# A change to a kernel

A Trainium2 kernel in raw Bass. Each change is traced through the code before it is run; then its result is given, and at the end why.

## The inputs

The reference program's inputs, by name, type and shape:

~~~text
L0_attn_x: float32 [2, 1024, 512]
L0_attn_Wq: float32 [512, 512]
L0_attn_Wk: float32 [512, 512]
L0_attn_Wv: float32 [512, 512]
L0_attn_Wg: float32 [512, 512]
L0_attn_Wo: float32 [512, 512]
L0_attn_gamma: float32 [512]
L0_attn_beta: float32 [512]
L0_ffn_base_w: float32 [512, 512]
L0_ffn_base_b: float32 [512]
L0_ffn_router_w: float32 [8, 512]
L0_ffn_router_b: float32 [8]
L0_ffn_lora_A: float32 [8, 512, 16]
L0_ffn_lora_B: float32 [8, 16, 512]
L1_attn_Wq: float32 [512, 512]
L1_attn_Wk: float32 [512, 512]
L1_attn_Wv: float32 [512, 512]
L1_attn_Wo: float32 [512, 512]
L1_attn_Wbeta: float32 [512, 16]
L1_attn_ln_w: float32 [16, 32]
L1_attn_ln_b: float32 [16, 32]
L1_attn_Wg1: float32 [512, 32]
L1_attn_Wg2: float32 [32, 512]
L1_attn_norm_w: float32 [512]
L1_ffn_gate_weight: float32 [16, 512]
L1_ffn_e_score_correction_bias: float32 [16]
L1_ffn_gate_proj: float32 [16, 352, 512]
L1_ffn_up_proj: float32 [16, 352, 512]
L1_ffn_down_proj: float32 [16, 512, 352]
L1_ffn_shared_gate_w: float32 [704, 512]
L1_ffn_shared_up_w: float32 [704, 512]
L1_ffn_shared_down_w: float32 [512, 704]
~~~

## The kernel

This version passes the check below. Parts that the changes do not touch are left out, as marked.

~~~python
from contextlib import ExitStack
import numpy as np
import concourse.bass as bass
from concourse import mybir
ALU = mybir.AluOpType
ACT = mybir.ActivationFunctionType
F32 = mybir.dt.float32
F32R = mybir.dt.float32r
U32 = mybir.dt.uint32
AX = mybir.AxisListType.X
P = 128
B, L, D, H = 2, 1024, 512, 16
DH = D // H
KC = D // P
NT = L // P
HG = P // DH
SUB = 32
NSUB = P // SUB
EXPERTS, RANK = 8, 16
FULL_RATE = 256
TTT = 16
NCH = P // TTT
MOE_E, MOE_I, MOE_G, TOP = 16, 352, 4, 6
NS = 2
SLOTS = 2 * P
# ... lines 26 to 30 left out
class Counter:
    def __init__(self, nc, name, per):
        self.sem, self.per = nc.alloc_semaphore(name=name), per
    def now(self, i):
        return i * self.per + self.per
    def last(self, i):
        return i * self.per
    def part(self, i, k):
        return i * self.per + k
class Phase:
    def __init__(self, nc, name):
        self.nc, self.name, self.counters, self.stack = nc, name, [], ExitStack()
    def counter(self, name, per=1):
        s = Counter(self.nc, f"{self.name}_{name}", per)
        self.counters.append(s)
        return s
    def counters_of_two(self, name, per=1):
        return [self.counter(f"{name}{b}", per) for b in range(2)]
    def sb(self, name, shape, dt=F32):
        return self.stack.enter_context(self.nc.sbuf_tensor(f"{self.name}_{name}", shape, dt))
    def sb2(self, name, shape, dt=F32):
        return [self.sb(f"{name}{b}", shape, dt) for b in range(2)]
# ... lines 53 to 56 left out
        self.nc.clear_and_free_semaphores([s.sem for s in self.counters])
# ... lines 58 to 63 left out
        last = pe.matmul(out, hi(c), wlo(c), start=False, stop=stop and c == n - 1, skip_group_check=True)
# ... lines 65 to 98 left out
class Norm:
# ... lines 100 to 113 left out
    def guesses(self, nc, act, i):
        act.wait_ge(self.var.sem, self.var.now(i))
        nc.scalar.activation(self.w[:, 1:2], self.w[:, 0:1], ACT.Ln).then_inc(self.log.sem, 1)
        act.wait_ge(self.log.sem, self.log.now(i))
        nc.scalar.activation(self.w[:, 2:3], self.w[:, 1:2], ACT.Exp, scale=-0.5).then_inc(self.guess.sem, 1)
# ... lines 119 to 129 left out
class Chain:
    def __init__(self, nc, name):
        self.sem, self.count = nc.alloc_semaphore(name=name), 0
    def step(self, eng, ins):
        self.count += 1
        ins.then_inc(self.sem, 1)
        eng.wait_ge(self.sem, self.count)
class RowNorm:
# ... lines 138 to 148 left out
    def guesses(self, act, n):
        act.wait_ge(self.var, n + 1)
        self.log.step(act, self.nc.scalar.activation(self.w[:, 1:2], self.w[:, 0:1], ACT.Ln))
        self.nc.scalar.activation(self.w[:, 2:3], self.w[:, 1:2], ACT.Exp, scale=-0.5).then_inc(self.guess, 1)
# ... lines 153 to 160 left out
def gated_recurrence(nc, K, bank, a):
    top = ExitStack()
# ... lines 163 to 168 left out
    ph = Phase(nc, "gla")
# ... lines 170 to 185 left out
    r, x1 = ph.sb("r", [P, D]), ph.sb2("x1", [P, D])
    ny, nx = RowNorm(nc, ph, "gla_ny", 1e-5), RowNorm(nc, ph, "gla_nx", 1e-5)
# ... lines 188 to 196 left out
    def rows(name, n):
        return a[name][n * P:(n + 1) * P, :]
    with nc.Block() as block:
        @block.sync
        def _(sp):
# ... lines 202 to 213 left out
            def store(n):
                sp.wait_ge(s["x1"], n + 1)
                sp.dma_start(rows("x1", n), x1[n % 2][:]).then_inc(x1_out[n % 2], 16)
# ... lines 217 to 250 left out
                nc.gpsimd.tensor_tensor(xt[n % 2][:], xt[n % 2][:], shift[:], ALU.add).then_inc(s["xb"], 1)
# ... lines 252 to 254 left out
        def _(act):
# ... lines 256 to 271 left out
            def gate(n):
# ... lines 273 to 297 left out
            def turned(n):
                act.wait_ge(s["QTp"], n + 1)
                if n:
                    act.wait_ge(s["y"], n)
                nc.scalar.copy(QT[:].rearrange(flat), PJ[2][:]).then_inc(s["QT"], 1)
                act.wait_ge(s["KTp"], n + 1)
                nc.scalar.copy(KT[:].rearrange(flat), PJ[3][:]).then_inc(s["KT"], 1)
# ... lines 305 to 349 left out
        def _(dve):
# ... lines 351 to 365 left out
                nc.vector.tensor_tensor(xTl[n % 2][:], xT[n % 2][:], xTh[n % 2][:].bitcast(F32), ALU.subtract).then_inc(s["xl"], 1)
            def gate(n):
# ... lines 368 to 450 left out
        def _(pe):
            def project(n, m):
                name, made = (("Wg", "z"), ("Wv", "v"), ("Wq", "q"), ("Wk", "k"))[m]
# ... lines 454 to 481 left out
            def turn(n):
                pe.wait_ge(s["Qr"], n + 1)
                for src, dst, made in ((Qr, PJ[2], "QTp"), (Kr, PJ[3], "KTp")):
                    for c in range(KC):
                        last = pe.transpose(dst[:, c * P:(c + 1) * P], src[:, c * P:(c + 1) * P], ident[:])
                    last.then_inc(s[made], 1)
# ... lines 488 to 532 left out
            pe.wait_ge(s["xl"], 1)
# ... lines 534 to 536 left out
            for n in range(N + 1):
# ... lines 538 to 540 left out
                if more:
                    pe.wait_ge(s["xl"], n + 2)
# ... lines 543 to 550 left out
                if n < N:
                    key_values(n)
                    turn(n)
# ... lines 554 to 557 left out
                if more:
                    pe.wait_ge(s["QT"], n + 1)
                    project(n + 1, 2)
                if n < N:
                    scores(n)
                if more:
                    project(n + 1, 3)
                if n < N:
                    outputs(n)
    nc.clear_and_free_semaphores([*s.values(), *w_in, *xT_in, *xt_in, *x1_out, az_done.sem, *ny.semaphores(), *nx.semaphores()])
    ph.end()
    top.close()
def by_chunk(t):
    return t.rearrange("p (g j d) -> p g j d", g=KC, j=HG)
def heads_of(t):
    return t.rearrange("p (h d) -> p h d", h=H)
def lora_and_projections(nc, K, bank, a):
    top = ExitStack()
    wide = {"base": D, "Wq3": D, "Wk3": D, "Wv3": D, "AR": FULL_RATE, "BG": H + DH}
    wh = {n: top.enter_context(nc.sbuf_tensor(f"ffn_{n}_hi", [P, KC, w], F32R)) for n, w in wide.items()}
    wl = {n: top.enter_context(nc.sbuf_tensor(f"ffn_{n}_lo", [P, KC, w], F32R)) for n, w in wide.items()}
    lbh = top.enter_context(nc.sbuf_tensor("ffn_loraB_hi", [P, D], F32R))
    lbl = top.enter_context(nc.sbuf_tensor("ffn_loraB_lo", [P, D], F32R))
# ... lines 581 to 592 stand in the diff
    idx, idf = ph.sb2("idx", [P, 8], U32), ph.sb2("idf", [P, 8])
    mask, ex, tot, neg = ph.sb2("mask", [P, EXPERTS]), ph.sb2("ex", [P, EXPERTS]), ph.sb2("tot", [P, 2]), ph.sb2("neg", [P, 1])
    mid, mh, ml = ph.sb2("mid", [P, P]), ph.sb2("mh", [P, P], F32R), ph.sb2("ml", [P, P], F32R)
    x2 = ph.sb2("x2", [P, D])
    q3, kn, sq, sg = ph.sb2("q3", [P, D]), ph.sb2("kn", [P, D]), ph.sb2("sq", [P, D]), ph.sb2("sg", [P, D])
    qe, one = ph.sb2("qe", [P, D]), ph.sb("one", [P, 1])
    kw = ph.sb2("kw", [P, 6, H])
    te = ph.sb2("te", [P, HG, KC, DH + 1])
    w_all, b_all, tm = ph.sb("w_all", [P, D]), ph.sb("b_all", [P, D]), ph.sb2("tm", [P, HG, KC])
    g1, g1T = ph.sb2("g1", [P, DH]), ph.sb2("g1T", [DH, P])
    qT, kT = ph.sb2("qT", [P, NCH, KC, HG, TTT]), ph.sb2("kT", [P, NCH, KC, HG, TTT])
    kk, own = ph.sb2("kk", [P, D]), ph.sb("own", [P, HG])
    def spread(dst, src):
        for j in range(HG):
            last = nc.scalar.activation(dst[:, :, :, j].rearrange("p n g t -> p g n t"), src[:].rearrange("p (g n t) -> p g n t", g=KC, t=TTT),
# ... lines 608 to 661 stand in the diff
            nc.gpsimd.memset(one[:], 1.0).then_inc(ones_made.sem, 1)
# ... lines 663 to 675 stand in the diff
                pool.wait_ge(s["te"][b].sem, s["te"][b].now(i))
                body = te[b][:, :, :, 0:DH]
                nc.gpsimd.tensor_tensor(body, b_all[:].rearrange("p (j g d) -> p j g d", j=HG, g=KC), body, ALU.subtract).then_inc(s["tb"][b].sem, 1)
                pool.wait_ge(s["tb"][b].sem, s["tb"][b].now(i))
                nc.gpsimd.tensor_tensor(body, body, w_all[:].rearrange("p (j g d) -> p j g d", j=HG, g=KC), ALU.mult).then_inc(s["tw"][b].sem, 1)
            def centred(b, i):
                pool.wait_ge(s["tm"][b].sem, s["tm"][b].now(i))
                body = te[b][:, :, :, 0:DH]
                nc.gpsimd.tensor_tensor(body, body, tm[b][:].unsqueeze(3).to_broadcast([P, HG, KC, DH]), ALU.subtract).then_inc(s["tc"][b].sem, 1)
            def goal(b, i):
# ... lines 686 to 696 stand in the diff
            act.wait_ge(ones_made.sem, ones_made.now(1))
            nc.scalar.preload_act_table_set("natural_log_exp_and_others")
            def lead_x1(b, i):
                act.wait_ge(s["x1T"][b].sem, s["x1T"][b].now(i))
                act.wait_ge(s["ffn"][b].sem, s["ffn"][b].last(i))
                nc.scalar.copy(x1h[b][:].rearrange("p c t -> p (c t)"), bk[b][3][:]).then_inc(s["x1h"][b].sem, 1)
            def soft(b, i):
                act.wait_ge(s["neg"][b].sem, s["neg"][b].now(i))
                nc.scalar.activation(ex[b][:], lg[b][:], ACT.Exp, bias=neg[b][:, 0:1]).then_inc(s["ex"][b].sem, 1)
            def lead_mid(b, i):
                act.wait_ge(s["midT"][b].sem, s["midT"][b].now(i))
# ... lines 708 to 719 stand in the diff
                act.wait_ge(s["kn1"][b].sem, s["kn1"][b].now(i))
                nc.scalar.activation(kw[b][:, 1], kw[b][:, 0], ACT.Ln).then_inc(s["kn2"][b].sem, 1)
                act.wait_ge(s["kn2"][b].sem, s["kn2"][b].now(i))
                nc.scalar.activation(kw[b][:, 2], kw[b][:, 1], ACT.Exp, scale=-0.5).then_inc(s["kn3"][b].sem, 1)
            def sigmoid(b, i, dst, src, e, log, made):
                nc.scalar.activation(dst[:], src, ACT.Exp, scale=-1.0).then_inc(s[e][b].sem, 1)
                act.wait_ge(s[e][b].sem, s[e][b].now(i))
                nc.scalar.activation(dst[:], dst[:], ACT.Ln, bias=one[:, 0:1]).then_inc(s[log][b].sem, 1)
                act.wait_ge(s[log][b].sem, s[log][b].now(i))
                nc.scalar.activation(dst[:], dst[:], ACT.Exp, scale=-1.0).then_inc(s[made][b].sem, 1)
            def gate_inputs(b, i):
                act.wait_ge(s["q"][b].sem, s["q"][b].now(i))
                act.wait_ge(s["q3"][b].sem, s["q3"][b].last(i))
                sigmoid(b, i, qe[b], bk[b][2][:], "q_e", "q_l", "qe")
            def gate_features(b, i):
                act.wait_ge(s["g1Tp"][b].sem, s["g1Tp"][b].now(i))
                nc.scalar.copy(g1T[b][:], bk[b][1][0:DH, FULL_RATE:FULL_RATE + P]).then_inc(s["g1T"][b].sem, 1)
            def keys_turned(b, i):
                act.wait_ge(s["stored"][b].sem, s["stored"][b].last(i))
                act.wait_ge(s["kTp"][b].sem, s["kTp"][b].now(i))
                spread(kT[b], bk[b][1]).then_inc(s["kT"][b].sem, 1)
                act.wait_ge(s["kn"][b].sem, s["kn"][b].now(i))
                nc.scalar.copy(kk[b][:].rearrange("p (j g d) -> p g j d", j=HG, d=DH), by_chunk(kn[b][:])).then_inc(s["kk"][b].sem, 1)
            def gate_out(b, i):
                act.wait_ge(s["gt"][b].sem, s["gt"][b].now(i))
                act.wait_ge(s["stored"][b].sem, s["stored"][b].last(i))
                sigmoid(b, i, sg[b], bk[b][0][:], "sg_e", "sg_l", "sg")
            def queries_turned(b, i):
                act.wait_ge(s["qTp"][b].sem, s["qTp"][b].now(i))
                act.wait_ge(s["stored"][b].sem, s["stored"][b].last(i))
# ... lines 750 to 756 stand in the diff
                    gate_out(*before)
                if front:
                    soft(*front)
# ... lines 760 to 780 stand in the diff
            def trail_x1(b, i):
                dve.wait_ge(s["x1h"][b].sem, s["x1h"][b].now(i))
                nc.vector.tensor_tensor(x1l[b][:].rearrange("p c t -> p (c t)"), bk[b][3][:],
                                        x1h[b][:].bitcast(F32).rearrange("p c t -> p (c t)"), ALU.subtract).then_inc(s["x1l"][b].sem, 1)
            def step(name, b, i, ins):
                ins.then_inc(s[name][b].sem, 1)
# ... lines 787 to 805 stand in the diff
            def trail_mid(b, i):
                dve.wait_ge(s["mh"][b].sem, s["mh"][b].now(i))
                nc.vector.tensor_tensor(ml[b][:], bk[b][3][:, 0:P], mh[b][:].bitcast(F32), ALU.subtract).then_inc(s["ml"][b].sem, 1)
# ... lines 809 to 815 stand in the diff
                nx[b].newton(nc, dve, i)
                nx[b].apply(nc, x2[b][:], x2[b][:]).then_inc(s["x2"][b].sem, 1)
            def trail_x2(b, i):
                dve.wait_ge(s["x2h"][b].sem, s["x2h"][b].now(i))
                nc.vector.tensor_tensor(xl[b][:].rearrange("p c t -> p (c t)"), bk[b][0][:],
# ... lines 821 to 879 stand in the diff
            def times(out, hi, lo, name, stop=True):
                return exact3(pe, out, lambda c: hi[:, c, :], lambda c: lo[:, c, :],
# ... lines 882 to 888 stand in the diff
            def rates(b, i):
                pe.wait_ge(s["x1l"][b].sem, s["x1l"][b].now(i))
                pe.wait_ge(s["kT"][b].sem, s["kT"][b].last(i))
                times(bk[b][1][:, 0:FULL_RATE], x1h[b], x1l[b], "AR").then_inc(s["lm"][b].sem, 1)
            def base(b, i):
                pe.wait_ge(s["qT"][b].sem, s["qT"][b].last(i))
                times(bk[b][2][:], x1h[b], x1l[b], "base", stop=False)
            def lora_lead(b, i):
                pe.wait_ge(s["mid"][b].sem, s["mid"][b].now(i))
                pe.transpose(bk[b][3][:, 0:P], mid[b][:], ident[:]).then_inc(s["midT"][b].sem, 1)
            def lora(b, i):
                pe.wait_ge(s["ml"][b].sem, s["ml"][b].now(i))
                exact3(pe, bk[b][2][:], lambda c: mh[b][:], lambda c: ml[b][:], lambda c: lbh[:], lambda c: lbl[:],
                       start=False, n=1).then_inc(s["ffn"][b].sem, 1)
            def gates_and_keys(b, i):
                pe.wait_ge(s["x2l"][b].sem, s["x2l"][b].now(i))
                times(bk[b][1][:, 0:H + DH], xh[b], xl[b], "BG").then_inc(s["bg"][b].sem, 1)
                times(bk[b][3][:], xh[b], xl[b], "Wk3").then_inc(s["k"][b].sem, 1)
            def turn_gate(b, i):
                pe.wait_ge(s["g1"][b].sem, s["g1"][b].now(i))
                pe.wait_ge(s["eta_e"][b].sem, s["eta_e"][b].now(i))
                pe.transpose(bk[b][1][0:DH, FULL_RATE:FULL_RATE + P], g1[b][:], ident[:]).then_inc(s["g1Tp"][b].sem, 1)
            def turn_keys(b, i):
                pe.wait_ge(s["g1T"][b].sem, s["g1T"][b].now(i))
                turn(b, i, kn[b], bk[b][1], "kn", "kTp")
            def gate_out(b, i):
                pe.wait_ge(s["te"][b].sem, s["te"][b].now(i))
# ... lines 916 to 947 stand in the diff
    ST, NI = NCH, NT
    STEPS, HALF = ST * NI, ST // 2
    ph = Phase(nc, "ttt")
    bS, bQ, bA, bC = bank[0:4]
    bH = bank[4:6]
    G = KC
    R64 = HG * TTT
    tri, seq = ph.sb("tri", [P, R64]), ph.sb("seq", [P, 2])
    w_row, w2 = ph.sb("w_row", [P, G, DH]), ph.sb("w2", [P, G, DH])
    zero = ph.sb("zero", [P, 2 * P])
    KQ = ph.sb2("KQ", [P, 2, B, ST, G, R64])
    kk = ph.sb2("kk", [P, ST, G, HG, DH])
    te = ph.sb2("te", [P, ST, G, DH + 1])
    qh = ph.sb2("qh", [P, ST, G, DH])
    S = ph.sb("S", [P, G, B, DH])
    am, cross = ph.sb("am", [P, G, R64]), ph.sb("cross", [P, G, R64])
    u, ub = ph.sb("u", [P, G, DH]), ph.sb("ub", [P, G, B, DH])
    c1, c2, c3, c4, c5, c6 = (ph.sb(f"c{k}", [P, G, DH]) for k in range(6))
    eps, m, re = ph.sb("eps", [P, 1]), ph.sb("m", [P, 6, G]), ph.sb("re", [P, G])
    s = {n: nc.alloc_semaphore(name=f"ttt_{n}") for n in (
        "consts", "zero", "eps", "w2", "s0", "S", "KH", "KS", "QS", "A", "KK", "cross", "sq", "s2", "sd", "xw", "r1", "v1", "rs", "re",
        "t", "hat", "gw", "p", "r2", "q", "v2", "u", "ub", "am", "SU", "AU", "qh")}
    cleared, in_KQ, in_te, qh_out = ([nc.alloc_semaphore(name=f"ttt_{n}{f}") for f in range(2)] for n in ("cleared", "in_KQ", "in_te", "qh_out"))
    def place(n):
        return n // ST % 2, n % ST
    def keys(n, g, b):
        f, r = place(n)
        return KQ[f][:, 0, b, r, g]
    def queries(n, g, b):
        f, r = place(n)
        return KQ[f][:, 1, b, r, g]
    def rows(name, i):
        return a[name][i * B * P:(i + 1) * B * P, :]
    with nc.Block() as block:
        @block.sync
        def _(sp):
            for t, src in ((tri, K["tri"]), (seq, K["seq"]), (w_row, a["ln_w"])):
                sp.dma_start(t[:] if len(t.shape) < 3 else t[:].rearrange("p g d -> p (g d)"), src).then_inc(s["consts"], 16)
            def load(i):
                f = i % 2
                if i >= 2:
                    sp.wait_ge(s["QS"], ST * (i - 1))
                    sp.wait_ge(s["KK"], ST * (i - 1))
                for k, name in enumerate(("ks", "qs")):
                    for b in range(B):
                        dst = KQ[f][:, k, b].rearrange("p n g t -> p (n g t)")
                        sp.dma_start(dst, rows(name, i)[b * P:(b + 1) * P, :]).then_inc(in_KQ[f], 16)
                sp.wait_ge(cleared[f], 1)
                if i >= 2:
                    sp.wait_ge(s["u"], ST * (i - 1))
                    sp.wait_ge(s["SU"], ST * (i - 1))
                for b in range(B):
                    keys_src = a["kk"][(i * B + b) * R64:(i * B + b + 1) * R64, :].rearrange("(j t) (n d) -> j t n d", j=HG, d=DH)
                    goal_src = rows("te", i)[b * P:(b + 1) * P, :].rearrange("(n t) (j e) -> j t n e", t=TTT, j=HG)
                    for j in range(HG):
                        r = slice(b * R64 + j * TTT, b * R64 + (j + 1) * TTT)
                        sp.dma_start(te[f][r].rearrange("t n g e -> t n (g e)"), goal_src[j]).then_inc(in_te[f], 16)
                        sp.dma_start(kk[f][r, :, :, j].rearrange("t n g d -> t (n g) d"), keys_src[j]).then_inc(in_te[f], 16)
            def store(i):
                sp.wait_ge(s["qh"], ST * (i + 1))
                for b in range(B):
                    dst = rows("qh", i)[b * P:(b + 1) * P, :].rearrange("(n t) (j e) -> j t n e", t=TTT, j=HG)
                    for j in range(HG):
                        r = slice(b * R64 + j * TTT, b * R64 + (j + 1) * TTT)
                        sp.dma_start(dst[j], qh[i % 2][r].rearrange("t n g e -> t n (g e)")).then_inc(qh_out[i % 2], 16)
            load(0)
            load(1)
            for i in range(NI):
                store(i)
                if i + 2 < NI:
                    load(i + 2)
# ... lines 1019 to 1021 left out
        def _(pool):
            nc.gpsimd.memset(zero[:], 0.0).then_inc(s["zero"], 1)
            nc.gpsimd.memset(kk[0][:], 0.0).then_inc(cleared[0], 1)
            nc.gpsimd.memset(kk[1][:], 0.0).then_inc(cleared[1], 1)
        @block.scalar
        def _(act):
            nc.scalar.preload_act_table_set("sqrt_and_others")
            def deviation(n):
# ... lines 1030 to 1032 left out
                nc.scalar.activation(c2[:].rearrange("p g e -> p (g e)"), bH[n % 2][:, 0:P], ACT.Square).then_inc(s["sq"], 1)
# ... lines 1034 to 1046 left out
            for n in range(STEPS):
                f, r = place(n)
# ... lines 1049 to 1059 left out
        def _(dve):
# ... lines 1061 to 1066 left out
            for n in range(STEPS):
                f, r = place(n)
# ... lines 1069 to 1175 left out
def attention_output(nc, K, bank, a, acc, xh, xl):
    N = B * NT
    ph = Phase(nc, "out")
    wf, wh, wl = ph.sb("w_raw", [P, KC, D]), ph.sb("w_hi", [P, KC, D], F32R), ph.sb("w_lo", [P, KC, D], F32R)
    tb, ob, xb = bank[0:2], bank[2:5], bank[5:7]
# ... lines 1181 to 1183 left out
    LOADS = 4
    qh, q3, sg, x2 = ([ph.sb(f"{n}{k}", [P, D]) for k in range(LOADS)] for n in ("qh", "q3", "sg", "x2"))
    sq, so, xc, wg, qg = (ph.sb2(n, [P, D]) for n in ("sq", "so", "xc", "wg", "qg"))
# ... lines 1187 to 1194 left out
    stored = nc.alloc_semaphore(name="out_stored")
    def rows(name, n):
        return a[name][n * P:(n + 1) * P, :]
# ... lines 1198 to 1203 left out
    with nc.Block() as block:
        @block.sync
        def _(sp):
            def load(n):
                if n >= LOADS:
                    sp.wait_ge(s["og"], n - LOADS + 1)
                for t, name in ((qh, "qh"), (sg, "sg"), (q3, "q3")):
                    sp.dma_start(t[n % LOADS][:], rows(name, n)).then_inc(rows_in[n % LOADS], 16)
# ... lines 1212 to 1303 left out
        def _(dve):
            def step(name, n, ins):
                ins.then_inc(s[name], 1)
                dve.wait_ge(s[name], n + 1)
# ... lines 1308 to 1406 left out
class Routing:
    def __init__(self, nc, ph, dve, bank, w6, slot6, expert_row):
# ... lines 1409 to 1412 left out
        self.order, self.token = ph.sb("order", [P, EXPERTS]), ph.sb("token", [P, 1])
# ... lines 1414 to 1418 left out
        self.tot, self.inv = ph.sb("tot", [P, N]), ph.sb("inv", [P, N])
        self.each, self.slot = ph.sb("each", [P, N, MOE_E]), ph.sb("slot", [P, N, MOE_E])
        self.load, self.taken, self.base = ph.sb("load", [P, MOE_E]), ph.sb("taken", [P, MOE_E]), ph.sb("base", [P, MOE_E])
        self.slot_f, self.of_tile, self.row = ph.sb("slot_f", [P, N, TOP]), ph.sb("of_tile", [P, TILES]), ph.sb("row", [P, TILES])
        self.scored, self.chain, self.chosen, self.counted, self.counts_read, self.placed = (
            nc.alloc_semaphore(name=f"route_{n}") for n in ("scored", "chain", "chosen", "counted", "counts_read", "placed"))
# ... lines 1425 to 1445 left out
    def equal_before(self, vals, m, lower):
        shape, a1 = [P, B * NT, m, m], self.view(self.c1, B * NT, m * m)
# ... lines 1448 to 1450 left out
    def larger(self, vals, m):
        half = B * NT // 2
        shape, a1, a2 = [P, half, m, m], self.view(self.c1, B * NT, m * m), self.view(self.c2, half, m * m)
# ... lines 1454 to 1488 left out
    def earlier_tiles(self):
        nc, N = self.nc, B * NT
        self.dve.wait_ge(self.counts_read, 2)
        shape, low = [P, N, MOE_E, N], self.low16[:].rearrange("p (n m) -> p n m", n=N)
# ... lines 1493 to 1512 left out
    def slots_of_tokens(self):
        nc, shape = self.nc, [P, B * NT, TOP, MOE_E]
# ... lines 1515 to 1520 left out
    def weights_of_tokens(self):
        nc, shape = self.nc, [P, B * NT, TOP, MOE_E]
# ... lines 1523 to 1538 left out
def shared_experts(nc, K, bank, a, acc, w6, slot6, x_row, y_row, expert_row, xh, xl):
    N, NB = B * NT, 4
    TB = N * P // NB
    ph = Phase(nc, "moe")
# ... lines 1543 to 1548 left out
    before, ones = ph.sb("before", [P, P]), ph.sb("ones", [P, P])
# ... lines 1550 to 1554 left out
    gate_in, consts, freed, lead, trail, logits_made, logits_out, logits_turned, given, listed, turned, rows_made = (
        nc.alloc_semaphore(name=f"slots_{n}") for n in
# ... lines 1557 to 1726 left out
def routed_experts(nc, K, bank, a, x_row, y_row, expert_row):
    ph = Phase(nc, "routed")
# ... lines 1729 to 1732 left out
    x, xh, xl = ph.sb2("x", [P, 2, D]), ph.sb2("xh", [P, KC, SLOTS], F32R), ph.sb2("xl", [P, KC, SLOTS], F32R)
# ... lines 1734 to 1743 left out
    asked, consts, zeroed = (nc.alloc_semaphore(name=f"routed_{n}") for n in ("asked", "consts", "zeroed"))
    with nc.Block() as block:
# ... lines 1746 to 1771 left out
                    pool.wait_ge(s["rows"].sem, s["rows"].part(i, r + 1))
# ... lines 1773 to 1797 left out
            act.wait_ge(s["turned"].sem, s["turned"].part(1, 1))
            turned_lead(0, s["xh"].sem)
# ... lines 1800 to 1815 left out
                    act.wait_ge(s["turned"].sem, s["turned"].part(i, r + 2))
                    turned_lead(q, s["xh"].sem)
# ... lines 1818 to 1842 left out
            dve.wait_ge(s["xh"].sem, s["xh"].part(1, 1))
            turned_trail(0, s["xl"].sem)
# ... lines 1845 to 1847 left out
                    dve.wait_ge(s["turned"].sem, s["turned"].part(i, r + 1))
# ... lines 1849 to 1853 left out
                    nc.vector.tensor_copy(wi[r][:], expert_row[:, bass.ds(i * 2 + r, 1)]).then_inc(s["rows"].sem, 1)
# ... lines 1855 to 1867 left out
                    dve.wait_ge(s["xh"].sem, s["xh"].part(i, r + 2))
                    turned_trail(q, s["xl"].sem)
        @block.tensor
        def _(pe):
            def turn(q):
                for c in range(KC):
                    for h in range(2):
                        o = (c % 2) * SLOTS + h * P
                        last = pe.transpose(t_bank[c // 2][:, o:o + P], x[q][:, h, c * P:(c + 1) * P], ident[:])
                last.then_inc(s["turned"].sem, 1)
# ... lines 1878 to 1885 left out
                    pe.wait_ge(s["xl"].sem, s["xl"].part(i, r + 1))
# ... lines 1887 to 1905 left out
def last_stage(nc, a, acc, w6):
    N = B * NT
    ph = Phase(nc, "last")
# ... lines 1909 to 1911 left out
    added, stats, aggr, root, negated, centred, inv, done, stored = (
        nc.alloc_semaphore(name=f"last_{n}") for n in ("added", "stats", "aggr", "root", "negated", "centred", "inv", "done", "stored"))
    y_in = [nc.alloc_semaphore(name=f"last_y_in{k}") for k in range(4)]
    with nc.Block() as block:
        @block.sync
        def _(sp):
            rows = a["y"].rearrange("(n p j) d -> n p (j d)", p=P, j=TOP)
# ... lines 1919 to 1974 left out
def shape_constants():
    N = B * NT
    tok = np.arange(P)
    sub, mid = tok // SUB, (tok // SUB) * SUB + SUB // 2 - 1
    src, dst = tok[:, None], tok[None, :]
# ... lines 1980 to 2045 left out
def build(nc, a, out):
# ... lines 2047 to 2050 left out
    a["kk"] = nc.dram_tensor("mid_kk", (B * NT * HG * TTT, NCH * P), F32).ap()
# ... lines 2052 to 2054 left out
    with ExitStack() as ctx:
        bank = [ctx.enter_context(nc.psum_tensor(f"bank{k}", [P, D], F32)) for k in range(8)]
# ... lines 2057 to 2059 left out
        top, columns = ExitStack(), ExitStack()
# ... lines 2061 to 2067 left out
        xh = columns.enter_context(nc.sbuf_tensor("cols_hi", [P, KC, N], F32R))
        xl = columns.enter_context(nc.sbuf_tensor("cols_lo", [P, KC, N], F32R))
# ... lines 2070 to 2085 left out
~~~

## The check

Each version is built for the chip and then run in the instruction-level simulator with its race detector on. The run must end, and the outputs must be finite and agree with the reference within bounds. A version can fail by a data race, a semaphore race, a deadlock, NaN or inf, wrong values, a read of memory that it has not written, or a refusal by the build. The simulator fills memory that was never written with NaN and refuses most reads of bytes that still belong to an earlier tile.

## Change 1, to the kernel above

~~~diff
--- before.py
+++ after.py
@@ -581,12 +581,13 @@
     load_split(nc, "ffn_w", [(a[n], wh[n][:].rearrange("p c n -> p (c n)"), wl[n][:].rearrange("p c n -> p (c n)"))
                              for n in wide] + [(a["loraB"], lbh[:], lbl[:])])
     ph = Phase(nc, "ffn")
+    LOADS = 4
     bk = [bank[0:4], bank[4:8]]
     ident = ph.sb("ident", [P, P])
     base_b, router_b = ph.sb("base_b", [P, D]), ph.sb("router_b", [P, EXPERTS])
     order = ph.sb("order", [P, EXPERTS])
     wg2 = ph.sb("wg2", [DH, D])
-    x1, xb = ph.sb2("x1", [P, D]), ph.sb2("xb", [P, D])
+    x1, xb = [ph.sb(f"x1{k}", [P, D]) for k in range(LOADS)], ph.sb2("xb", [P, D])
     x1h, x1l = ph.sb2("x1h", [P, KC, P], F32R), ph.sb2("x1l", [P, KC, P], F32R)
     xh, xl = ph.sb2("xh", [P, KC, P], F32R), ph.sb2("xl", [P, KC, P], F32R)
     lg, top8 = ph.sb2("lg", [P, EXPERTS]), ph.sb2("top8", [P, 8])
@@ -608,54 +609,71 @@
                                         ACT.Copy, scale=own[:, j:j + 1])
         return last
     s = {}
-    for n, per in [("x1_in", 16), ("xb", 1), ("x1T", 1), ("x1h", 1), ("x1l", 1), ("lm", 1), ("lg", 1), ("top", 1),
-                   ("idx", 1), ("idf", 1), ("m1", 1), ("mask", 1), ("neg", 1), ("ex", 1), ("em", 1), ("tot", 1), ("inv", 1),
-                   ("gate", 1), ("mid", 1), ("midT", 1), ("mh", 1), ("ml", 1), ("ffn", 1), ("r", 1), ("x2", 1),
+    for n, per in [("xb", 1), ("x1T", 1), ("x1h", 1), ("x1l", 1), ("lm", 1),
+                   ("neg", 1), ("ex", 1), ("mid", 1), ("midT", 1), ("mh", 1), ("ml", 1), ("ffn", 1), ("r", 1), ("x2", 1),
                    ("x2T", 1), ("x2h", 1), ("x2l", 1), ("bg", 1), ("q", 1), ("k", 1), ("v", 1), ("q3", 1), ("eta", 1),
-                   ("sq", 1), ("ss", 1), ("kn1", 1), ("kn2", 1), ("kn3", 1), ("kn4", 1), ("m1b", 1), ("m2b", 1), ("kr", 1), ("kn", 1), ("te", 1), ("tb", 1), ("tw", 1), ("ts", 1), ("tm", 1), ("tc", 1),
+                   ("sq", 1), ("kn1", 1), ("kn2", 1), ("kn3", 1), ("kn", 1), ("te", 1), ("tb", 1), ("tw", 1), ("tm", 1), ("tc", 1),
                    ("eta2", 1), ("qTp", 1), ("kTp", 1), ("qT", 1), ("kT", 1), ("g1", 1), ("g1Tp", 1), ("g1T", 1), ("gt", 1), ("sg", 1),
-                   ("eta_e", 1), ("eta_1", 1), ("qe", 1), ("q_e", 1), ("q_l", 1), ("sg_e", 1), ("sg_l", 1),
-                   ("kk", 1), ("stored", 16 * 10)]:
+                   ("eta_e", 1), ("qe", 1), ("q_e", 1), ("q_l", 1), ("sg_e", 1), ("sg_l", 1),
+                   ("kk", 1), ("x2_out", 16), ("te_out", 16), ("stored", 16 * 8)]:
         s[n] = ph.counters_of_two(n, per)
     nx = [Norm(ph, "nx", b, 1e-5) for b in range(2)]
     consts = ph.counter("consts", 16 * 8)
+    x1_in = [ph.counter(f"x1_in{k}", 16) for k in range(LOADS)]
     TILE_ORDER = [(b, i) for i in range(1, NT + 1) for b in (1, 0)]
-    HALVES = list(zip([*TILE_ORDER, None], [None, *TILE_ORDER], [None, None, *TILE_ORDER]))
+    ORDER = list(zip([*TILE_ORDER, None, None], [None, *TILE_ORDER, None], [None, None, *TILE_ORDER]))
     ones_made = ph.counter("ones", 1)
+    links = Chain(nc, "ffn_links")
     with nc.Block() as block:
         def rows(name, i, b):
             return a[name][bass.ds((i * 2 + (b - 2)) * P, P), :]
+        def place(b, i):
+            n = 2 * i - 1 - b
+            return n % LOADS, n // LOADS + 1
+        def x1_landed(eng, b, i):
+            k, turn = place(b, i)
+            eng.wait_ge(x1_in[k].sem, x1_in[k].now(turn))
+            return x1[k]
         @block.sync
         def _(sp):
             for t, src in ((ident, K["ident"]), (base_b, a["base_b"]), (router_b, a["router_b"]), (order, K["order"]),
                            (wg2, a["Wg2"]), (w_all, a["w_all"]), (b_all, a["b_all"]), (own, K["own"])):
                 sp.dma_start(t[:], src).then_inc(consts.sem, 16)
             def load(b, i):
-                sp.wait_ge(s["x1T"][b].sem, s["x1T"][b].last(i))
-                sp.wait_ge(s["xb"][b].sem, s["xb"][b].last(i))
-                sp.dma_start(x1[b][:], rows("x1", i, b)).then_inc(s["x1_in"][b].sem, 16)
-            def store(b, i):
-                for made, buf, name in (("x2", x2, "x2"), ("q3", q3, "q3"), ("kT", kT, "ks"), ("qT", qT, "qs")):
-                    sp.wait_ge(s[made][b].sem, s[made][b].now(i))
-                    src = buf[b][:] if len(buf[b].shape) == 2 else buf[b][:].rearrange("p n g j t -> p (n g j t)")
-                    sp.dma_start(rows(name, i, b), src).then_inc(s["stored"][b].sem, 16)
+                k, _ = place(b, i)
+                if i > LOADS // 2:
+                    sp.wait_ge(s["x1T"][b].sem, s["x1T"][b].now(i - LOADS // 2))
+                    sp.wait_ge(s["xb"][b].sem, s["xb"][b].now(i - LOADS // 2))
+                sp.dma_start(x1[k][:], rows("x1", i, b)).then_inc(x1_in[k].sem, 16)
+            def store(b, i, made, buf, name, out="stored"):
+                sp.wait_ge(s[made][b].sem, s[made][b].now(i))
+                src = buf[b][:] if len(buf[b].shape) == 2 else buf[b][:].rearrange("p n g j t -> p (n g j t)")
+                sp.dma_start(rows(name, i, b), src).then_inc(s[out][b].sem, 16)
+            def store_keys(b, i):
+                store(b, i, "kT", kT, "ks")
                 sp.wait_ge(s["kk"][b].sem, s["kk"][b].now(i))
                 by_step = a["kk"][bass.ds((i * 2 + (b - 2)) * HG * TTT, HG * TTT), :].rearrange("(j t) (n e) -> j n t e", j=HG, n=NCH)
                 for j in range(HG):
                     sp.dma_start(by_step[j], kk[b][:, j * P:(j + 1) * P]).then_inc(s["stored"][b].sem, 16)
+            def store_goals(b, i):
                 sp.wait_ge(s["tc"][b].sem, s["tc"][b].now(i))
                 sp.wait_ge(s["eta2"][b].sem, s["eta2"][b].now(i))
-                sp.dma_start(rows("te", i, b), te[b][:].rearrange("p j g d -> p (j g d)")).then_inc(s["stored"][b].sem, 16)
-                sp.wait_ge(s["sg"][b].sem, s["sg"][b].now(i))
-                sp.dma_start(rows("sg", i, b), sg[b][:]).then_inc(s["stored"][b].sem, 16)
-            load(1, 1)
-            load(0, 1)
+                sp.dma_start(rows("te", i, b), te[b][:].rearrange("p j g d -> p (j g d)")).then_inc(s["te_out"][b].sem, 16)
+            for i in range(1, LOADS // 2 + 1):
+                for b in (1, 0):
+                    load(b, i)
             for b, i in TILE_ORDER:
-                if i < NT:
-                    load(b, i + 1)
-                store(b, i)
+                if i + LOADS // 2 <= NT:
+                    load(b, i + LOADS // 2)
+                store(b, i, "x2", x2, "x2", "x2_out")
+                store_keys(b, i)
+                store(b, i, "q3", q3, "q3")
+                store(b, i, "sg", sg, "sg")
+                store(b, i, "qT", qT, "qs")
+                store_goals(b, i)
             for b in range(2):
-                sp.wait_ge(s["stored"][b].sem, s["stored"][b].now(NT))
+                for out in ("x2_out", "te_out", "stored"):
+                    sp.wait_ge(s[out][b].sem, s[out][b].now(NT))
         @block.gpsimd
         def _(pool):
             ph.credit(pool)
@@ -663,13 +681,13 @@
             pool.wait_ge(ones_made.sem, ones_made.now(1))
             pool.wait_ge(consts.sem, consts.now(1))
             def with_bias(b, i):
-                pool.wait_ge(s["x1_in"][b].sem, s["x1_in"][b].now(i))
+                loaded = x1_landed(pool, b, i)
                 pool.wait_ge(s["r"][b].sem, s["r"][b].last(i))
-                nc.gpsimd.tensor_tensor(xb[b][:], x1[b][:], base_b[:], ALU.add).then_inc(s["xb"][b].sem, 1)
+                nc.gpsimd.tensor_tensor(xb[b][:], loaded[:], base_b[:], ALU.add).then_inc(s["xb"][b].sem, 1)
             def rates(b, i):
                 pool.wait_ge(s["eta"][b].sem, s["eta"][b].now(i))
                 sig = kw[b][:, 5].rearrange("p (g j) -> p g j", g=KC)
-                pool.wait_ge(s["stored"][b].sem, s["stored"][b].last(i))
+                pool.wait_ge(s["te_out"][b].sem, s["te_out"][b].last(i))
                 nc.gpsimd.tensor_tensor(te[b][:, :, :, DH].rearrange("p j g -> p g j"), sig, sig,
                                         ALU.add).then_inc(s["eta2"][b].sem, 1)
             def goals(b, i):
@@ -686,11 +704,11 @@
                 goals(b, i)
                 rates(b, i)
                 centred(b, i)
-            for front, back, _ in HALVES:
+            for front, _, before in ORDER:
                 if front:
                     with_bias(*front)
-                if back:
-                    goal(*back)
+                if before:
+                    goal(*before)
         @block.scalar
         def _(act):
             act.wait_ge(consts.sem, consts.now(1))
@@ -708,12 +726,14 @@
                 nc.scalar.copy(mh[b][:], bk[b][3][:, 0:P]).then_inc(s["mh"][b].sem, 1)
             def lead_x2(b, i):
                 act.wait_ge(s["x2T"][b].sem, s["x2T"][b].now(i))
-                act.wait_ge(s["q"][b].sem, s["q"][b].last(i))
+                act.wait_ge(s["v"][b].sem, s["v"][b].last(i))
                 nc.scalar.copy(xh[b][:].rearrange("p c t -> p (c t)"), bk[b][0][:]).then_inc(s["x2h"][b].sem, 1)
-            def keys_squared(b, i):
+            def features_and_rates(b, i):
                 act.wait_ge(s["bg"][b].sem, s["bg"][b].now(i))
                 nc.scalar.copy(g1[b][:], bk[b][1][:, H:H + DH]).then_inc(s["g1"][b].sem, 1)
+                act.wait_ge(s["eta2"][b].sem, s["eta2"][b].last(i))
                 nc.scalar.activation(kw[b][:, 5], bk[b][1][:, 0:H], ACT.Exp, scale=-1.0).then_inc(s["eta_e"][b].sem, 1)
+            def keys_squared(b, i):
                 act.wait_ge(s["k"][b].sem, s["k"][b].now(i))
                 nc.scalar.activation(sq[b][:], bk[b][3][:], ACT.Square).then_inc(s["sq"][b].sem, 1)
             def keys_root(b, i):
@@ -750,7 +770,7 @@
                 spread(qT[b], bk[b][2]).then_inc(s["qT"][b].sem, 1)
             lead_x1(1, 1)
             lead_x1(0, 1)
-            for front, back, before in HALVES:
+            for front, back, before in ORDER:
                 if back:
                     lead_x2(*back)
                 if before:
@@ -760,21 +780,20 @@
                 if before:
                     queries_turned(*before)
                 if back:
-                    keys_squared(*back)
-                    keys_root(*back)
+                    features_and_rates(*back)
                 if front:
                     lead_mid(*front)
                 if back:
+                    keys_squared(*back)
+                    keys_root(*back)
                     gate_features(*back)
+                if front:
+                    nx[front[0]].guesses(nc, act, front[1])
+                if back:
                     if back[1] < NT:
                         lead_x1(back[0], back[1] + 1)
                     keys_turned(*back)
-                if front:
-                    nx[front[0]].guesses(nc, act, front[1])
-                if back:
                     gate_inputs(*back)
-            gate_out(*TILE_ORDER[-1])
-            queries_turned(*TILE_ORDER[-1])
         @block.vector
         def _(dve):
             dve.wait_ge(consts.sem, consts.now(1))
@@ -787,19 +806,19 @@
                 dve.wait_ge(s[name][b].sem, s[name][b].now(i))
             def route(b, i):
                 dve.wait_ge(s["lm"][b].sem, s["lm"][b].now(i))
-                step("lg", b, i, nc.vector.tensor_tensor(lg[b][:], bk[b][1][:, P:P + EXPERTS], router_b[:], ALU.add))
+                links.step(dve, nc.vector.tensor_tensor(lg[b][:], bk[b][1][:, P:P + EXPERTS], router_b[:], ALU.add))
                 nc.vector.memset(neg[b][:], 0.0)
-                step("top", b, i, nc.vector.max(top8[b][:], lg[b][:]))
+                links.step(dve, nc.vector.max(top8[b][:], lg[b][:]))
                 nc.vector.tensor_scalar(neg[b][:], top8[b][:, 0:1], -1.0, None, ALU.mult).then_inc(s["neg"][b].sem, 1)
-                step("idx", b, i, nc.vector.max_index(idx[b][:], top8[b][:], lg[b][:]))
-                step("idf", b, i, nc.vector.tensor_copy(idf[b][:], idx[b][:]))
-                step("m1", b, i, nc.vector.tensor_scalar(mask[b][:], order[:], idf[b][:, 0:1], None, ALU.is_equal))
-                step("mask", b, i, nc.vector.scalar_tensor_tensor(mask[b][:], order[:], idf[b][:, 1:2], mask[b][:], ALU.is_equal, ALU.add))
+                links.step(dve, nc.vector.max_index(idx[b][:], top8[b][:], lg[b][:]))
+                links.step(dve, nc.vector.tensor_copy(idf[b][:], idx[b][:]))
+                links.step(dve, nc.vector.tensor_scalar(mask[b][:], order[:], idf[b][:, 0:1], None, ALU.is_equal))
+                links.step(dve, nc.vector.scalar_tensor_tensor(mask[b][:], order[:], idf[b][:, 1:2], mask[b][:], ALU.is_equal, ALU.add))
                 dve.wait_ge(s["ex"][b].sem, s["ex"][b].now(i))
-                step("em", b, i, nc.vector.tensor_tensor(ex[b][:], ex[b][:], mask[b][:], ALU.mult))
-                step("tot", b, i, nc.vector.tensor_reduce(tot[b][:, 0:1], ex[b][:], AX, ALU.add))
-                step("inv", b, i, nc.vector.reciprocal(tot[b][:, 1:2], tot[b][:, 0:1]))
-                step("gate", b, i, nc.vector.tensor_scalar(ex[b][:], ex[b][:], tot[b][:, 1:2], 2.0, ALU.mult, ALU.mult))
+                links.step(dve, nc.vector.tensor_tensor(ex[b][:], ex[b][:], mask[b][:], ALU.mult))
+                links.step(dve, nc.vector.tensor_reduce(tot[b][:, 0:1], ex[b][:], AX, ALU.add))
+                links.step(dve, nc.vector.reciprocal(tot[b][:, 1:2], tot[b][:, 0:1]))
+                links.step(dve, nc.vector.tensor_scalar(ex[b][:], ex[b][:], tot[b][:, 1:2], 2.0, ALU.mult, ALU.mult))
                 nc.vector.tensor_tensor(mid[b][:].rearrange("p (e r) -> p e r", e=EXPERTS),
                                         bk[b][1][:, 0:P].rearrange("p (e r) -> p e r", e=EXPERTS),
                                         ex[b][:].unsqueeze(2).to_broadcast([P, EXPERTS, RANK]), ALU.mult).then_inc(s["mid"][b].sem, 1)
@@ -809,7 +828,7 @@
             def norm_stats(b, i):
                 dve.wait_ge(s["ffn"][b].sem, s["ffn"][b].now(i))
                 dve.wait_ge(s["xb"][b].sem, s["xb"][b].now(i))
-                dve.wait_ge(s["stored"][b].sem, s["stored"][b].last(i))
+                dve.wait_ge(s["x2_out"][b].sem, s["x2_out"][b].last(i))
                 step("r", b, i, nc.vector.tensor_tensor(x2[b][:], bk[b][2][:], xb[b][:], ALU.add))
                 nx[b].stats(nc, dve, i, x2[b][:])
             def norm_apply(b, i):
@@ -821,59 +840,64 @@
                                         xh[b][:].bitcast(F32).rearrange("p c t -> p (c t)"), ALU.subtract).then_inc(s["x2l"][b].sem, 1)
             def keys(b, i):
                 dve.wait_ge(s["sq"][b].sem, s["sq"][b].now(i))
-                step("ss", b, i, nc.vector.tensor_reduce(kw[b][:, 0], heads_of(sq[b][:]), AX, ALU.add))
+                links.step(dve, nc.vector.tensor_reduce(kw[b][:, 0], heads_of(sq[b][:]), AX, ALU.add))
                 nc.vector.tensor_scalar(kw[b][:, 0], kw[b][:, 0], 1e-6, None, ALU.add).then_inc(s["kn1"][b].sem, 1)
                 dve.wait_ge(s["kn3"][b].sem, s["kn3"][b].now(i))
-                step("kn4", b, i, nc.vector.tensor_tensor(kw[b][:, 3], kw[b][:, 2], kw[b][:, 2], ALU.mult))
-                step("m1b", b, i, nc.vector.tensor_tensor(kw[b][:, 3], kw[b][:, 3], kw[b][:, 0], ALU.mult))
-                step("m2b", b, i, nc.vector.tensor_scalar(kw[b][:, 3], kw[b][:, 3], -0.5, 1.5, ALU.mult, ALU.add))
-                step("kr", b, i, nc.vector.tensor_tensor(kw[b][:, 4], kw[b][:, 3], kw[b][:, 2], ALU.mult))
+                links.step(dve, nc.vector.tensor_tensor(kw[b][:, 3], kw[b][:, 2], kw[b][:, 2], ALU.mult))
+                links.step(dve, nc.vector.tensor_tensor(kw[b][:, 3], kw[b][:, 3], kw[b][:, 0], ALU.mult))
+                links.step(dve, nc.vector.tensor_scalar(kw[b][:, 3], kw[b][:, 3], -0.5, 1.5, ALU.mult, ALU.add))
+                links.step(dve, nc.vector.tensor_tensor(kw[b][:, 4], kw[b][:, 3], kw[b][:, 2], ALU.mult))
                 dve.wait_ge(s["kk"][b].sem, s["kk"][b].last(i))
                 step("kn", b, i, nc.vector.tensor_tensor(heads_of(kn[b][:]), heads_of(bk[b][3][:]),
                                                       kw[b][:, 4].unsqueeze(2).to_broadcast([P, H, DH]), ALU.mult))
             def gates(b, i):
                 dve.wait_ge(s["eta_e"][b].sem, s["eta_e"][b].now(i))
-                step("eta_1", b, i, nc.vector.tensor_scalar(kw[b][:, 5], kw[b][:, 5], 1.0, None, ALU.add))
+                links.step(dve, nc.vector.tensor_scalar(kw[b][:, 5], kw[b][:, 5], 1.0, None, ALU.add))
                 nc.vector.reciprocal(kw[b][:, 5], kw[b][:, 5]).then_inc(s["eta"][b].sem, 1)
+            def queries(b, i):
                 dve.wait_ge(s["qe"][b].sem, s["qe"][b].now(i))
                 dve.wait_ge(s["stored"][b].sem, s["stored"][b].last(i))
                 nc.vector.tensor_tensor(q3[b][:], bk[b][2][:], qe[b][:], ALU.mult).then_inc(s["q3"][b].sem, 1)
             def targets(b, i):
                 dve.wait_ge(s["kn"][b].sem, s["kn"][b].now(i))
                 dve.wait_ge(s["v"][b].sem, s["v"][b].now(i))
+                dve.wait_ge(s["te_out"][b].sem, s["te_out"][b].last(i))
                 nc.vector.tensor_tensor(te[b][:, :, :, 0:DH].rearrange("p j g d -> p g j d"), by_chunk(bk[b][0][:]),
                                         by_chunk(kn[b][:]), ALU.subtract).then_inc(s["te"][b].sem, 1)
             def means(b, i):
                 dve.wait_ge(s["tw"][b].sem, s["tw"][b].now(i))
-                step("ts", b, i, nc.vector.tensor_reduce(tm[b][:].rearrange("p j g -> p (j g)"), te[b][:, :, :, 0:DH].rearrange("p j g d -> p (j g) d"), AX, ALU.add))
+                links.step(dve, nc.vector.tensor_reduce(tm[b][:].rearrange("p j g -> p (j g)"), te[b][:, :, :, 0:DH].rearrange("p j g d -> p (j g) d"), AX, ALU.add))
                 nc.vector.tensor_scalar(tm[b][:], tm[b][:], 1.0 / DH, None, ALU.mult).then_inc(s["tm"][b].sem, 1)
             trail_x1(1, 1)
             trail_x1(0, 1)
-            for front, back, _ in HALVES:
+            for front, back, before in ORDER:
+                if before:
+                    targets(*before)
                 if back:
                     trail_x2(*back)
                 if front:
                     route(*front)
-                if back:
-                    keys(*back)
+                if before:
+                    means(*before)
                 if front:
                     trail_mid(*front)
                 if back:
-                    targets(*back)
+                    keys(*back)
+                    gates(*back)
                 if front:
                     norm_stats(*front)
-                if back and back[1] < NT:
-                    trail_x1(back[0], back[1] + 1)
-                if front:
                     norm_apply(*front)
                 if back:
-                    gates(*back)
-                    means(*back)
+                    if back[1] < NT:
+                        trail_x1(back[0], back[1] + 1)
+                    queries(*back)
         @block.tensor
         def _(pe):
             pe.wait_ge(consts.sem, consts.now(1))
             def turn(b, i, src, dst, got, made):
                 pe.wait_ge(s[got][b].sem, s[got][b].now(i))
+                turned(b, src, dst, made)
+            def turned(b, src, dst, made):
                 for c in range(KC):
                     last = pe.transpose(dst[:, c * P:(c + 1) * P], src[:, c * P:(c + 1) * P], ident[:])
                 last.then_inc(s[made][b].sem, 1)
@@ -882,7 +906,7 @@
                               lambda c: wh[name][:, c, :], lambda c: wl[name][:, c, :], stop=stop)
             def turn_x1(b, i):
                 pe.wait_ge(s["kn"][b].sem, s["kn"][b].last(i))
-                turn(b, i, x1[b], bk[b][3], "x1_in", "x1T")
+                turned(b, x1_landed(pe, b, i), bk[b][3], "x1T")
             def turn_x2(b, i):
                 pe.wait_ge(s["sg_e"][b].sem, s["sg_e"][b].last(i))
                 turn(b, i, x2[b], bk[b][0], "x2", "x2T")
@@ -916,32 +940,32 @@
                 pe.matmul(bk[b][0][:], g1T[b][:], wg2[:], start=True, stop=True).then_inc(s["gt"][b].sem, 1)
             turn_x1(1, 1)
             turn_x1(0, 1)
-            for front, back, before in HALVES:
+            for front, back, before in ORDER:
+                if front:
+                    rates(*front)
                 if back:
                     turn_x2(*back)
-                if front:
-                    rates(*front)
                 if before:
-                    turn(*before, q3[before[0]], bk[before[0]][2], "q3", "qTp")
+                    b, i = before
+                    gate_out(b, i)
+                    turn(b, i, q3[b], bk[b][2], "q3", "qTp")
                 if back:
                     gates_and_keys(*back)
                 if front:
+                    lora_lead(*front)
                     base(*front)
-                    lora_lead(*front)
                 if back:
-                    b, i = back
-                    times(bk[b][0][:], xh[b], xl[b], "Wv3").then_inc(s["v"][b].sem, 1)
+                    turn_gate(*back)
                 if front:
                     lora(*front)
                 if back:
-                    turn_gate(b, i)
+                    b, i = back
+                    times(bk[b][2][:], xh[b], xl[b], "Wq3").then_inc(s["q"][b].sem, 1)
                     if i < NT:
                         turn_x1(b, i + 1)
                     turn_keys(b, i)
-                    times(bk[b][2][:], xh[b], xl[b], "Wq3").then_inc(s["q"][b].sem, 1)
-                    gate_out(b, i)
-            b, i = TILE_ORDER[-1]
-            turn(b, i, q3[b], bk[b][2], "q3", "qTp")
+                    times(bk[b][0][:], xh[b], xl[b], "Wv3").then_inc(s["v"][b].sem, 1)
+    nc.clear_and_free_semaphores([links.sem])
     ph.end()
     top.close()
 def ttt_recurrence(nc, K, bank, a):
~~~

### Trace

1. The diff, hunk by hunk.
 - Buffers: `x1` goes from 2 to 4 tiles.
 - Semaphores: 18 paired counters go. `x2_out`, `te_out`, four `x1_in{k}` and the chain `links` come. `stored` drops to 16*8.
 - Loop table: `HALVES` becomes `ORDER`, with one more trip.
 - SP: `load` takes a slot, stores are split and reordered.
 - Pool: `with_bias` reads `x1_landed`, `rates` waits `te_out`, `goal` takes `before`.
 - ACT: `lead_x2` waits `v`, the `eta_e` write waits `eta2`, the order moves and the tail goes.
 - DVE: steps go to `links`, `targets`/`means` move to `before`, `queries` is split off.
 - PE: `turned` is new. `gate_out` moves to `before`, Wq3 and Wv3 swap places, and `lora_lead` precedes `base`.

2. Trips. `TILE_ORDER` has 16 tiles, T0=(1,1), T1=(0,1), T2=(1,2), up to T15=(0,8). All three lists in `ORDER` are 18 long. On trip t, F=T[t], B=T[t-1], A=T[t-2]. F and A share b with i one apart, and B has the other b. Trip 0 has F only, trip 16 has B=T15 and A=T14, trip 17 has A=T15. The old PE and ACT tails are replaced by trip 17, so no tile is lost.

3. x1 slots. `n = 2 * i - 1 - b` gives T0→0, T1→1, T4→4. T4 uses k=0, turn 2. `now(turn)` is 16*turn+16, so turn 1 waits for 32. Counters start with one `per` from `ph.credit(pool)`, whose body is left out. `consts.now(1)` = 256 against 128 from DMAs shows the same sum. Does an early DMA fool a wait? 32 needs both the credit and the load. T4, on turn 2, waits for 48, and its load first waits `x1T.now(1)` and `xb.now(1)`, which are the PE and Pool reads of the old tile. Both readers call `x1_landed` before reading. Reuse is covered.

4. Space. x1 adds 4096 B. The split weights take 2*2352*16 = 75264 B, the lora tiles 4096 B, and the phase tiles about 108.8 KB. That is near 188,100 B of about 212,992, so some 24 KB is free apart from unseen small tiles. Semaphores go down: 36 removed, 9 added.

5. `stored`: kT, four kk pieces (HG=4), q3, sg and qT make 8, matching 16*8. Can a wait at `last(i)` be filled by tile i's own pieces? The first piece of tile i needs kT(i), and `keys_turned` waits `stored.last(i)` before writing kT. So no increment of tile i precedes that full value. `x2_out` and `te_out` each get one 16 per tile, and each buffer's writers wait `last(i)` first: `norm_stats`, `targets`, and Pool `rates`. The closing SP loop waits all three at `now(NT)`.

6. `links`: 10 steps in route, 5 in keys, 1 in gates, 1 in means. Each increment is followed by a DVE wait on its exact count, on one engine. Every replaced `step` sat in the same place, so the same-engine read-after-write waits remain. No removed name is waited on in the printed lines.

7. PE banks on trip t. `rates(F)` writes bk[b][1] after kT(A) was read. `turn_x2(B)` writes bk[b'][0] after `sg_e` of T[t-3]. `gate_out(A)` overwrites v(A) after `te(A)`. The q3 turn overwrites q(A) after `q3(A)`, which follows qe. Wk3(B) replaces midT(B), already read since `lora(B)` waited `ml`. `base(F)` waits `qT.last(i)`, which is qT(A). `lora_lead(F)` uses bk[b][3], free after `x1l`. `turn_gate(B)` waits `g1` and `eta_e`. `turn_x1` waits `kn(B)`, after the `sq` read. `turn_keys` waits `g1T` and `kn`. Wv3(B) follows `x2l(B)`, when both readers of x2T are done. Between `base` and `lora` only bk[b'] is touched, so the accumulation bits in bk[b][2] survive. ACT and DVE readers of one bank stay serialized: x2h→x2l, sq→kn, qe→q3, mh→ml.

8. SBUF reuse. The last matmul reading xh/xl is now Wv3, and `lead_x2` waits `v.last`; `trail_x2` waits x2h. `g1T` is rewritten after `g1Tp(B)`, while its old reader `gate_out` of T[t-3] ran on PE at trip t-1. MATMULs complete in program order. Does delaying `targets` let kn be overwritten? kn[b] of A is read by `targets(A)` on trip t, and the next write is `keys(F)` on t+1, behind DVE's wait on `tw` in `means(A)`, which Pool increments after `te(A)`. PE's and ACT's reads are covered by `kk.last`. kw[:,5] of the previous tile is read by Pool one trip later, and ACT now waits `eta2.last(i)`. tm's next reduce waits `tw`, which follows Pool's old `centred`. x2[b] is rewritten after `x2_out(A)` and `ffn(F)`, which is later on PE than `turn_x2(A)`. q3's old PE read precedes its qT store, counted in `stored.last`.

9. Deadlock, trip t middle. `targets(A)` needs v(A), kn(A) from t-1; this frees `gate_out(A)` on PE, then ACT's sigmoid. x2T→x2h→x2l frees BG and Wk3. `route(F)` gets ex after ACT's `gate_out(A)`; mid frees `lora_lead`, and `queries_turned(A)` gives qT, which frees `base`. `features_and_rates(B)` frees `turn_gate`. midT→mh, and `means(A)` gets tw from Pool before `trail_mid`. ml frees `lora`, and ffn is out. sq→kn1→kn3→kn runs before `guesses(F)` on ACT and before `norm_stats(F)` on DVE. Then come q, x1T(T[t+1]), x1h, kTp, kT, qe and q3. Every wait points backward.

10. Does SP close a circle? `norm_stats(F)` needs x2_out(A), which SP issues after all of T[t-3]. Its te, sg and qT come from trip t-1. The load before it, T[t+2], waits x1T and xb of T[t-2], both done. `keys_turned(B)` and `queries(B)` need stored(T[t-3]), also trip t-1. T[j+4] is loaded at SP's j-th tile, reached once trip j+1 has ended, and first read on trip j+3. First trips pass on credits.

11. Operands. `loaded[:]` and the q3 turn are the same SBUF shapes. Pool touches no PSUM. `b, i` on PE is reassigned from `back` before later use. The values computed are unchanged.

12. Forecast. No fault was found. The riskiest new access is the exponential into kw[:,5] while Pool lags a tile, closed by `act.wait_ge(s["eta2"][b].sem, s["eta2"][b].last(i))`. The `te` delay is closed by the `te_out` waits. The left-out credit code is the remaining uncertainty. A pass is expected.

Verdict before the run: it passes the check (chance of passing: 88 in 100).

### Result

The version passed the check. It also gave the right result on a Trainium2 chip.

## Why change 1 passed

A near version failed with a data race:

~~~text
RaceCondition: Single-core race (core 0)
WRITE(ffn_kw1) without proper synchronization with prior op READ(ffn_kw1) which is Pool instruction #32, but this WRITE is only synchronized with Pool instructions through #31.
Prior Instruction I-7605 :  PL TensorTensor wait:S[ffn_te_out1]>=16 out=[dt.float32@ffn_te1_set+32:[[528, 128], [33, 4], [132, 4]]] in=[dt.float32@ffn_kw1_set+80:[[96, 128], [1, 16]], dt.float32@ffn_kw1_set+80:[[96, 128], [1, 16]]] op=AluOpType.add  update:S[ffn_eta21]++1
[cut]
~~~

From that version to this one:

~~~diff
--- before.py
+++ after.py
@@ -732,4 +732,5 @@
                 act.wait_ge(s["bg"][b].sem, s["bg"][b].now(i))
                 nc.scalar.copy(g1[b][:], bk[b][1][:, H:H + DH]).then_inc(s["g1"][b].sem, 1)
+                act.wait_ge(s["eta2"][b].sem, s["eta2"][b].last(i))
                 nc.scalar.activation(kw[b][:, 5], bk[b][1][:, 0:H], ACT.Exp, scale=-1.0).then_inc(s["eta_e"][b].sem, 1)
             def keys_squared(b, i):
~~~

The delicate place is `kw[b][:, 5]`. ACT writes it in `features_and_rates`, DVE turns it into the rate, and Pool's `rates` reads it as `sig`. The change moves Pool's `goal` from the `back` tile to `before`, one trip later, and that read stands behind `te`, `tb`, `tw` and a wait on `te_out`. On the same `b`, the next tile's `eta_e` write comes one trip after that, and the other waits ahead of it (`bg`, `eta2` apart) do not show that Pool's add has completed.

`act.wait_ge(s["eta2"][b].sem, s["eta2"][b].last(i))` closes it: `eta2` is incremented by that very Pool add, and `last(i)` asks for the previous tile's count.

The near version lacks only this line. Its message names a WRITE of `ffn_kw1` against Pool instruction #32, a TensorTensor reading `ffn_kw1_set+80` twice and incrementing `ffn_eta21`, with the writer synchronized only through #31. The message does not print the writer; it is likely the ACT exponential that the missing line precedes.

The rule, from the message: a write must be ordered after the completion of the prior read, and synchronization through the preceding Pool instruction is not enough.

The trace in hindsight. The forecast was right. Step 8 decided it with "ACT now waits `eta2.last(i)`", and step 12 named this access and its line as the riskiest; the near version's race confirms both.

Step 4's "36 removed, 9 added" holds: the diff drops 18 paired counters, the old `x1_in` among them, which is 36 semaphores, and adds `x2_out` and `te_out` in pairs, four `x1_in{k}` and `links`, which is 9.

Step 3's credit of one `per` rested on left-out lines, inferred from `consts.now(1)` = 256 against 128 from DMAs; the pass is consistent with it. Step 4's 108.8 KB sum was open to unseen tiles, and the build accepted the space. The pass and the chip run settle the doubts on credits and deadlock for this version.

To carry over. When a consumer on one engine is moved a loop trip later, list each buffer it reads and check that the next writer is ordered after the completion of that very read, not only after an earlier instruction of the same engine.
